# A change to a kernel

A Trainium2 kernel in raw Bass. Each change is traced through the code before it is run; then its result is given, and at the end why.

## The kernel

This version passes the check below. Parts that the changes do not touch are left out, as marked.

~~~python
from contextlib import ExitStack, contextmanager
import numpy as np
import concourse.bass as bass
from concourse import mybir
F32 = mybir.dt.float32
BF16 = mybir.dt.bfloat16
I32 = mybir.dt.int32
I16 = mybir.dt.int16
ALU = mybir.AluOpType
ACT = mybir.ActivationFunctionType
AX = mybir.AxisListType
P = 128
D = 64
DE = 16
T = 4
GE = T * P
SLOTS = 4
ATT = 2 * D + DE
REC = 82
# ... lines 20 to 27 left out
HEADS = 4
def at_least(eng, sem, value):
    if not isinstance(value, int) or value > 0:
        eng.wait_ge(sem, value)
def steps(eng, n, body, unroll=SLOTS, end=0, fill=None, filled=0):
    rounds = n // unroll
    assert n % unroll == 0 and rounds > 1 + end
    def one(r, with_fill):
        for k in range(unroll):
            body(r * unroll + k, k, r)
            if with_fill:
                fill(k, r)
    one(0, fill is not None and filled > 0)
    loop_fill = min(filled, rounds - end) if fill is not None else 1
    if loop_fill > 1:
        with eng.Fori(1, loop_fill) as r:
            one(r, True)
    if loop_fill < rounds - end:
        with eng.Fori(loop_fill, rounds - end) as r:
            one(r, False)
    for r in range(rounds - end, rounds):
        one(r, fill is not None and r < filled)
def before(g, k, r, by=1):
    return (g - by, (k - by) % SLOTS, r if k >= by else r - 1)
def after(g, k, r, unroll=SLOTS):
    return (g + 1, (k + 1) % unroll, r if k < unroll - 1 else r + 1)
def stage(f, lag, n, g, k, r, unroll=SLOTS):
    if not isinstance(g, int) or 0 <= g - lag < n:
        f(g - lag, (k - lag) % unroll, r + (k - lag) // unroll)
def pipeline(eng, n, body, late, unroll=SLOTS, fill=None, filled=0):
    steps(eng, n, body, unroll, end=1, fill=fill, filled=filled)
    for g in range(n, n + late):
        body(g, g % unroll, g // unroll)
# ... lines 61 to 82 left out
def bcast(ap, axis, n):
# ... lines 84 to 86 left out
    return a.broadcast_to(shape)
# ... lines 88 to 90 left out
    ROWS[_name] = slice(ROWS["_end"] if ROWS else 0, (ROWS["_end"] if ROWS else 0) + _n)
    ROWS["_end"] = ROWS[_name].stop
def program(nc, x, src, dst, ea16, ea64, rowvec, wtab0, w_e, wtab1, w2, wtab2, watt_e, wgru, bgru, w1, w3, out):
    N, E = x.shape[0], src.shape[0]
    NBLK = -(-N // P)
    NB = NBLK + NBLK % 2
# ... lines 97 to 102 stand in the diff
        def dram(name, shape, dt=F32):
            return nc.dram_tensor(name, shape, dt).ap()
        def sb_in(ctx, name, shape, dt=F32):
            return ctx.enter_context(nc.sbuf_tensor(name, shape, dt))
        def ps_in(ctx, name, shape, dt=F32):
            return ctx.enter_context(nc.psum_tensor(name, shape, dt))
        held = []
        def sem_in(ctx, name):
            held.append(nc.alloc_semaphore(name))
            return held[-1]
# ... lines 113 to 121 left out
        keyp = dram("keyp", (1 + E + PAD,), I32)
        srcp = dram("srcp", (E + PAD,), I32)
        key16 = dram("key16", (E + PAD,), I16)
        lastp = dram("lastp", (E + PAD,), I32)
        startp = dram("startp", (E + PAD,))
        eap = dram("eap", (E + PAD, DE))
        rec = dram("rec", (NG * GE, REC), I32)
        tab0 = dram("tab0", (NB * P, D))
        tab1 = dram("tab1", (NB * P, D))
# ... lines 131 to 136 stand in the diff
        identb = sb("identb", [P, P], BF16)
        iota_b = sb("iota_b", [P, P], BF16)
        pcol = sb("pcol", [P, 1])
        X = sb("X", [P, NB, D])
        H = sb("H", [P, NB, D])
        blk = sb("blk", [P, 2, NG], I32)
        base_node = sb("base_node", [P, 1, NG])
        goff = sb("goff", [P, NG], I32)
# ... lines 145 to 149 left out
        def lent(at, n, dt):
            per = 1 if dt is F32 or dt is I32 else 2
            return raw[:, 2 * at:2 * at + 2 * n // per].bitcast(dt)
        posf = lent((PTW - KEPT) // 2, EPP, F32)
# ... lines 154 to 164 left out
        with phase() as ctx:
# ... lines 166 to 170 left out
            s_id, s_x, s_fill, s_dma, s_ones, s_cast = (sem_in(ctx, n) for n in (
# ... lines 172 to 174 left out
            def _(pool):
                pool.memset(ident[:], 0.0).then_inc(s_id, 1)
                pool.wait_ge(s_id, 1)
                pool.affine_select(out=ident[:], in_=ident[:], compare_op=ALU.not_equal, fill=1.0, base=0,
                                   pattern=[[-1, P]], channel_multiplier=1).then_inc(s_id, 1)
                pool.iota(ii[:], [[1, P]], base=0, channel_multiplier=0).then_inc(s_id, 1)
                pool.iota(pi[:], [[0, 1]], base=0, channel_multiplier=1).then_inc(s_id, 1)
            @block.vector
            def _(dve):
# ... lines 184 to 188 left out
                dve.memset(ones[:], 1.0).then_inc(s_ones, 1)
# ... lines 190 to 193 left out
                dve.tensor_copy(identb[:], ident[:]).then_inc(s_cast, 1)
            @block.sync
            def _(sp):
                sp.dma_start(rows[:], rowvec.partition_broadcast(P)).then_inc(s_dma, 16)
                sp.wait_ge(s_x, 1)
                sp.dma_start(X[:, 0:NBLK - 1, :], x[0:P * (NBLK - 1), :].rearrange("(b p) d -> p b d", p=P)).then_inc(s_dma, 16)
                sp.dma_start(X[0:last_rows, NBLK - 1, :], x[P * (NBLK - 1):N, :]).then_inc(s_dma, 16)
                sp.dma_start(keyp[1:1 + E].rearrange("(a b) -> a b", a=16), dst.rearrange("(a b) -> a b", a=16)).then_inc(s_dma, 16)
                sp.dma_start(srcp[0:E].rearrange("(a b) -> a b", a=16), src.rearrange("(a b) -> a b", a=16)).then_inc(s_dma, 16)
                sp.wait_ge(s_fill, 4)
                sp.dma_start(keyp[1 + E:1 + E + PAD].rearrange("(p c) -> p c", p=P), fk[:, 0:8]).then_inc(s_dma, 16)
                sp.dma_start(keyp[0:1].rearrange("(p c) -> p c", p=1), fk[0:1, 0:1]).then_inc(s_dma, 16)
                sp.dma_start(srcp[E:E + PAD].rearrange("(p c) -> p c", p=P), fk[:, 8:16]).then_inc(s_dma, 16)
                sp.dma_start(eap[E:E + PAD, :].rearrange("(p c) d -> p (c d)", p=P), z16[:]).then_inc(s_dma, 16)
                sp.dma_start(lastp[E:E + PAD].rearrange("(p c) -> p c", p=P), fk[:, 0:8]).then_inc(s_dma, 16)
                sp.dma_start(startp[E:E + PAD].rearrange("(p c) -> p c", p=P), fk[:, 8:16].bitcast(F32)).then_inc(s_dma, 16)
                sp.dma_start(key16[E:E + PAD].rearrange("(p c) -> p c", p=P), fk16[:]).then_inc(s_dma, 16)
                sp.wait_ge(s_dma, 16 * 12)
        with phase() as ctx:
# ... lines 213 to 228 left out
            prevk = posf.bitcast(I32)
            nextk = raw[:, PTW - 2 * EPP:PTW].bitcast(I32)
# ... lines 231 to 238 left out
            digit = sb_in(ctx, "digit", [P, 1], I32)
            shift = sb_in(ctx, "shift", [P, 2])
            bound = sb_in(ctx, "bound", [P, 4])
            chunk = sb_in(ctx, "chunk", [P, 1], I32)
            firstk = sb_in(ctx, "firstk", [P, 1])
            begin = sb_in(ctx, "begin", [P, NR])
            small = [sb_in(ctx, f"small{o}", [P, 6, P]) for o in range(2)]
# ... lines 246 to 255 stand in the diff
            ps_f = ps_in(ctx, "ps_f", [P, 512])
            s_k, s_nb, s_gi, s_sel, s_pre, s_dv, s_rows, s_kk = (sem_in(ctx, n) for n in (
                "keys_landed", "neighbours_landed", "group_iota", "selectors", "prepared", "derived", "derived_stored", "keys_kept"))
            s_fr, s_chunk, s_piece, s_lb, s_ct = (sem_in(ctx, n) for n in (
                "first_keys_spread", "chunk_found", "chunk_gathered", "bounds_found", "counts_spread"))
            s_m1, s_sum, s_tot, s_sm, s_past, s_psg, s_tab = (sem_in(ctx, n) for n in (
                "block_mask", "column_sums", "prefix_sums", "table_steps", "past_ready", "group_sums", "group_sums_read"))
# ... lines 263 to 268 stand in the diff
            s_rz, s_rm, s_rec = (sem_in(ctx, n) for n in ("record_zeroed", "record_marked", "records_set"))
            n_rec = -(-NG * T // RUN)
            with nc.Block() as block:
                @block.sync
                def _(sp):
                    sp.dma_start(keys[0], dst.rearrange("(p c) -> p c", p=P)).then_inc(s_k, 16)
                    sp.dma_start(keys[1], src.rearrange("(p c) -> p c", p=P)).then_inc(s_k, 16)
                    sp.dma_start(prevk, keyp[0:E].rearrange("(p c) -> p c", p=P)).then_inc(s_nb, 16)
                    sp.dma_start(nextk, keyp[2:2 + E].rearrange("(p c) -> p c", p=P)).then_inc(s_nb, 16)
                    sp.wait_ge(s_dv, 5)
                    sp.dma_start(lastp[0:E].rearrange("(p c) -> p c", p=P), nextk).then_inc(s_rows, 16)
                    sp.dma_start(startp[0:E].rearrange("(p c) -> p c", p=P), posf).then_inc(s_rows, 16)
                    sp.dma_start(key16[0:E].rearrange("(p c) -> p c", p=P), key16s).then_inc(s_rows, 16)
                    sp.wait_ge(s_rows, 48)
                    sp.dma_start(eap[0:E, :].rearrange("(a b) d -> a (b d)", a=64), ea16.rearrange("(a b) d -> a (b d)", a=64)).then_inc(s_eap, 16)
                    sp.wait_ge(s_rm, 1)
                    places = rec.rearrange("(p r) c -> p r c", p=P)
# ... lines 286 to 296 stand in the diff
                        pool.wait_ge(s_sel, n)
                    pool.memset(sel_f[:], 0.0).then_inc(s_sel, 1)
                    pool.memset(own[:], 0.0).then_inc(s_sel, 1)
                    pool.memset(pick[:], 0.0).then_inc(s_sel, 1)
                    pool.memset(sub_f[:], -1.0).then_inc(s_sel, 1)
                    pool.wait_ge(s_sel, 4)
                    top_row = 3 * (BR - 1)
                    for d in range(3):
                        chosen(sel_f, BR, 3, -top_row - d, float(256 ** d), 5 + 2 * d)
                        chosen(own, BR, 3, -top_row - d, 1.0, 6 + 2 * d)
                    chosen(pick, BR, 3, -top_row, 1.0, 11)
                    pool.affine_select(out=sub_f[:], in_=sub_f[:], compare_op=ALU.is_ge, fill=0.0, base=0,
                                       pattern=[[-1, P]], channel_multiplier=1).then_inc(s_sel, 1)
# ... lines 310 to 318 left out
                def _(dve):
                    def chain_on(sem):
                        n = 0
                        def do(ins):
                            nonlocal n
                            n += 1
                            ins.then_inc(sem, 1)
                            dve.wait_ge(sem, n)
# ... lines 327 to 335 left out
                    dve.scalar_tensor_tensor(nextk, nextk.bitcast(F32), float(FAR), keys[0], ALU.mult, ALU.add).then_inc(s_dv, 1)
# ... lines 337 to 347 left out
                    dve.wait_ge(s_gi, 1)
# ... lines 349 to 360 left out
                    for i in range(NR):
# ... lines 362 to 366 left out
                        dve.tensor_tensor_scan(below[i][0:K3], ps_all[0:K3, 0:EPP], mask[0:K3, 0], 0.0, ALU.add, ALU.bypass).then_inc(s_tot, 1)
# ... lines 368 to 371 left out
                    dve.scalar_tensor_tensor(bound[:, 3:4], bound[:, 1:2], float(EPP), bound[:, 3:4], ALU.mult, ALU.add).then_inc(s_lb, 1)
                    dve.wait_ge(s_ct, 1)
                    for o in range(2):
                        c, gf, gend, pad, padsum, at = (small[o][:, k, :] for k in range(6))
                        if o == 0:
                            do(dve.tensor_copy(gf, ps_c[:, 0, :]))
                            do(dve.memset(c, 0.0))
                            do(dve.tensor_tensor(c[:, 0:P - 1], gf[:, 1:P], gf[:, 0:P - 1], ALU.subtract))
                        else:
                            do(dve.memset(c, 0.0))
                            do(dve.tensor_copy(c[:, 0:NBLK], ps_c[:, 1, 0:NBLK]))
                        do(dve.tensor_scalar(gf, c, float(GE - 1), None, ALU.add))
                        do(dve.tensor_copy(gi[:, o, :], gf))
                        do(dve.tensor_scalar(gi[:, o, :], gi[:, o, :], 9, None, ALU.arith_shift_right))
                        do(dve.tensor_copy(gf, gi[:, o, :]))
                        do(dve.tensor_tensor_scan(gend, gf, gf, 0.0, ALU.add, ALU.bypass))
                        do(dve.scalar_tensor_tensor(pad, gf, float(GE), c, ALU.mult, ALU.subtract))
                        do(dve.tensor_tensor(at, gend, gf, ALU.subtract))
# ... lines 390 to 396 stand in the diff
                        for c in range(NSL):
                            a, b = 512 * c, min(NG, 512 * c + 512)
                            nt += 1
                            dve.wait_ge(s_psg, nt)
                            at_least(dve, s_tab, nt - 1)
                            do(dve.tensor_scalar(fo[:, a:b], ps_g[:, nt % 2, 0:b - a], float(NB), None, ALU.min))
                            if o == 0:
                                do(dve.tensor_scalar(base_node[:, 0, a:b], fo[:, a:b], float(P), None, ALU.mult))
                            dve.tensor_copy(blk[:, o, a:b], fo[:, a:b]).then_inc(s_tab, 1)
                    dve.wait_ge(s_tab, 2 * NSL)
                    for c in range(NSL):
                        a, b = 512 * c, min(NG, 512 * c + 512)
                        nt += 1
                        dve.wait_ge(s_psg, nt)
# ... lines 411 to 417 stand in the diff
                                                    begin[0:K3, i:i + 1]))
                        whole = below[i].bitcast(I32)
                        do(dve.tensor_scalar(whole[0:K3], below[i][0:K3], begin[0:K3, i:i + 1], None, ALU.add))
                        do(dve.tensor_tensor(whole[0:K3], whole[0:K3], digit[0:K3, 0:1].broadcast_to([K3, EPP]), ALU.arith_shift_right))
                        do(dve.tensor_scalar(whole[0:K3], whole[0:K3], 255, None, ALU.bitwise_and))
# ... lines 423 to 425 left out
                    for i in range(NR):
# ... lines 427 to 431 left out
                        def kept(j, u):
                            b = j + BR * i
                            for h, cs in enumerate(halves):
# ... lines 435 to 437 left out
                                dve.copy_predicated(posf[:, x:y], mask[:, u, x:y].bitcast(I16), ps_all[:, x:y]).then_inc(s_place, 1)
# ... lines 439 to 445 left out
                def _(pe):
                    pe.wait_ge(s_pre, 1)
                    pe.matmul(ps_f[:, 0:P], firstk[:].broadcast_to([P, P]), ident[:], start=True, stop=True).then_inc(s_fr, 1)
                    for i in range(NR):
                        def column_sums(j, u):
# ... lines 451 to 453 left out
                            for a, b in chunks:
                                mm = pe.matmul(ps_all[0:K3, a:b], band[:, bass.ds(j * 3, K3)], mask[:, u, a:b],
                                               start=isinstance(j, int) and j == 0, stop=isinstance(j, int) and j == per[i] - 1)
                            mm.then_inc(s_sum, 1)
                        by_two(pe, per[i], column_sums)
                    pe.wait_ge(s_tot, NR)
                    for i in range(NR):
                        pe.matmul(ps_c[:, 1, BR * i:BR * i + per[i]], below[i][0:K3, EPP - 1:EPP].broadcast_to([K3, P]), pick[0:K3, 0:per[i]],
                                  start=True, stop=True)
                    pe.wait_ge(s_lb, 1)
                    pe.matmul(ps_c[:, 0, :], bound[:, 3:4].broadcast_to([P, P]), ident[:], start=True, stop=True).then_inc(s_ct, 1)
                    pe.wait_ge(s_past, 1)
                    nt = 0
                    for o, w in ((0, None), (1, None), (0, 1)):
                        for c in range(NSL):
                            a, b = 512 * c, min(NG, 512 * c + 512)
                            nt += 1
                            at_least(pe, s_tab, nt - 2)
# ... lines 472 to 477 stand in the diff
                            b = j + BR * i
                            pe.wait_ge(s_m2, b + 1)
                            for h, cs in enumerate(halves):
                                at_least(pe, s_place, b * len(halves) - (len(halves) - 1 - h))
                                for x, y in cs:
                                    pe.matmul(ps_all[:, x:y], sub[:], mask[:, u, x:y], start=True, stop=False)
                                    mm = pe.matmul(ps_all[:, x:y], sel[0:K3, bass.ds(j, 1)].broadcast_to([K3, P]), dig[i][0:K3, x:y], start=False, stop=True)
                                mm.then_inc(s_rank[h], 1)
                        by_two(pe, per[i], places)
        ACC = sb("ACC", [P, NB + 1, HEADS * (D // HEADS + 1)])
        def in_place_of_h(ctx, *buffers):
            views, used = [], 0
            lent = SLOTS * T * sum(width for _, width in buffers) <= NB * D
            for name, width in buffers:
                size = SLOTS * T * width
                views.append(H[:].rearrange("p b d -> p (b d)")[:, used:used + size].rearrange("p (k t c) -> p k t c", k=SLOTS, t=T)
                             if lent else sb_in(ctx, name, [P, SLOTS, T, width]))
# ... lines 495 to 498 left out
            def do(ins):
                nonlocal n
                n += 1
                ins.then_inc(sem, 1)
                eng.wait_ge(sem, n)
            return do
        def layer_input(layer):
            with phase() as ctx:
                st = sb_in(ctx, f"ln_stat{layer}", [P, 4, NB])
                epsc = sb_in(ctx, f"ln_eps{layer}", [P, 1])
                s_v, s_var, s_std = (sem_in(ctx, f"{n}{layer}") for n in ("ln_steps", "ln_var_ready", "ln_std_ready"))
# ... lines 510 to 530 left out
        def node_tables(layer, weights, width, n_gather, table, fold=False):
            n_pt = width - n_gather
            PT = PT2 if layer == 2 else PT1
            with phase() as ctx:
# ... lines 535 to 539 left out
                ps_t = ps_in(ctx, f"ps_t{layer}", [P, 2, 512])
                ps_w = ps_in(ctx, f"ps_w{layer}", [P, 2, 512])
                s_w, s_one, s_fold, s_hb, s_t, s_hT, s_mm, s_st, s_p0, s_r, s_p1, s_pt = (sem_in(ctx, f"{n}{layer}") for n in (
                    "weights_landed", "ones_row", "weights_folded", "block_copied", "block_turned", "turned_copied", "rows_ready", "rows_staged",
                    "first_part", "first_rest", "second_part", "rows_kept"))
                s_out = [sem_in(ctx, f"rows_stored{layer}_{k}") for k in range(2)]
                with nc.Block() as block:
# ... lines 547 to 557 left out
                    def _(dve):
                        dve.memset(hT[D:D + 1, :, :], 1.0).then_inc(s_one, 1)
                        if fold:
                            dve.wait_ge(s_w, 16)
                            dve.tensor_tensor(w[0:D, D:2 * D], w[0:D, D:2 * D], w[0:D, 0:D], ALU.subtract).then_inc(s_fold, 1)
# ... lines 563 to 565 left out
                        def keep(b, k, r):
                            dve.wait_ge(s_st, b + 1)
                            part = [PT[:, bass.ds(b, 1), i, 0:n_pt].rearrange("p a d -> p (a d)") for i in range(3)]
                            settle(dve)
                            dve.tensor_copy(part[0], ps_w[:, k, n_gather:width]).then_inc(s_p0, 1)
                            dve.wait_ge(s_p0, b + 1)
                            at_least(dve, s_pt, b)
                            dve.tensor_tensor(rest[:], ps_w[:, k, n_gather:width], part[0], ALU.subtract).then_inc(s_r, 1)
                            dve.wait_ge(s_r, b + 1)
                            settle(dve)
                            dve.tensor_copy(part[1], rest[:]).then_inc(s_p1, 1)
                            dve.wait_ge(s_p1, b + 1)
                            dve.tensor_tensor(part[2], rest[:], part[1], ALU.subtract).then_inc(s_pt, 1)
                        one_ahead(dve, NB, (copy, -1), (keep, 0))
                    @block.tensor
                    def _(pe):
# ... lines 582 to 584 left out
                        def body(b, k, r):
# ... lines 586 to 588 left out
                            pe.transpose(ps_t[0:D, k, 0:P], hb[:, k, :], ident[:]).then_inc(s_t, 1)
# ... lines 590 to 604 left out
        def attention(layer, order, table, heads, width, we, n_val):
            R = table.shape[1]
            PT = PT2 if layer == 2 else PT1
            VC = n_val // heads + 1
# ... lines 609 to 612 left out
            with phase() as ctx:
# ... lines 614 to 623 left out
                else:
                    rs = sbl("rs", [P, SLOTS, T, REC], I32)
# ... lines 626 to 629 left out
                if layer == 0:
                    G, oh, Gv = in_place_of_h(ctx, (f"G{layer}", R), (f"oh{layer}", P), (f"Gv{layer}", R))
                else:
                    G, oh = in_place_of_h(ctx, (f"G{layer}", R), (f"oh{layer}", P))
# ... lines 634 to 654 left out
                V = sbl("V", [P, T, heads, VC])
# ... lines 656 to 663 left out
                ps_a = ps_in(ctx, f"ps_a{layer}", [P, 512])
                zv = [ps_z[:, b, 0:tpb * width].rearrange("p (t c) -> p t c", t=tpb) for b in range(banks)]
                s_w, s_mi, s_eac = seml("ea_weights"), seml("maxima_set"), seml("ea_together")
                s_ld = [seml(f"edges_landed{k}_") for k in range(SLOTS)]
# ... lines 668 to 679 left out
                with nc.Block() as block:
# ... lines 681 to 725 left out
                    def _(dve):
# ... lines 727 to 735 left out
                        def onehot(g, k, r):
# ... lines 737 to 817 left out
                        def keep(g, k, r):
                            acc = ACC[:, bass.ds(blocks[0], 1), 0:heads * VC].rearrange("p a (h c) -> p (a h) c", h=heads)
                            dve.wait_ge(s_corr, g + 1)
                            at_least(dve, s_done, g)
                            dve.tensor_tensor(acc, acc, bcast(corr[:, k % 2], 2, VC), ALU.mult).then_inc(s_sc, 1)
                            dve.wait_ge(s_sc, g + 1)
                            dve.wait_ge(s_acc, g + 1)
                            dve.tensor_tensor(acc, acc, ps_a[:, 0:heads * VC].rearrange("p (h c) -> p h c", h=heads), ALU.add).then_inc(s_done, 1)
# ... lines 826 to 852 left out
                    def _(pe):
                        pe.wait_ge(s_w, 16 * T)
                        pe.wait_ge(s_sel, 1)
                        def turn(g, k, r):
# ... lines 857 to 859 left out
                            for t in range(T):
                                mm = pe.transpose(ps_oh[:, t, :], ohb[:, q, t, :], identb[:])
# ... lines 862 to 868 left out
                            mm = pe.transpose(ps_ea[0:T * DE, 0:P], ea[:, k], ident[:])
                            mm.then_inc(s_eaP, 1)
                        def turn_scores(g, k, r):
                            pe.wait_ge(s_lp, g + 1)
                            at_least(pe, s_lTc, g)
                            for t in range(T):
                                mm = pe.transpose(ps_lT[0:2 * heads, t * P:(t + 1) * P], lgp[:, t].rearrange("p a h -> p (a h)"), identb[:])
# ... lines 876 to 890 left out
                        def key_rows(g, k, r):
                            blk_g = pe.value_load(blk[0:1, order, bass.ds(g, 1)], min_val=0, max_val=NB)
                            pe.wait_ge(s_ohN, g + 1)
                            for t in range(T):
                                for i in range(3):
                                    mm = pe.matmul(zv[t // tpb][:, t % tpb, :], ohN[:, k, t, :], PT[:, bass.ds(blk_g, 1), i, 0:width].rearrange("p a c -> p (a c)"),
                                                   start=False, stop=(i == 2 and t % tpb == tpb - 1))
                            mm.then_inc(s_z, 1)
                        def edge_maxima(g, k, r):
# ... lines 900 to 902 left out
                            for t in range(T):
                                for i in range(2):
                                    mm = pe.matmul(ps_m[:, t * heads:(t + 1) * heads], ohN[:, k, t, :], mnp[:, i], start=(i == 0), stop=(i == 1))
# ... lines 906 to 993 left out
        def source_attention():
            U = AHEAD
            R, width, v0 = ATT + D, ATT, ATT
            VC = D + 1
            PT = PT2
            att = rows[:, ROWS["w_att2"]]
            tpb = T // 2
            with phase() as ctx:
# ... lines 1002 to 1045 left out
                with nc.Block() as block:
# ... lines 1047 to 1085 left out
                    def _(dve):
# ... lines 1087 to 1135 left out
                        def keep(g, k, r, b):
                            acc = ACC[:, bass.ds(b, 1), 0:VC].rearrange("p a c -> p (a c)")
                            dve.wait_ge(s_corr, g + 1)
                            dve.wait_ge(s_acc, g + 1)
                            at_least(dve, s_done, g)
                            settle(dve)
                            dve.scalar_tensor_tensor(acc, acc, corr[:, k % SLOTS:k % SLOTS + 1], ps_a[:, k % 2, 0:VC], ALU.mult, ALU.add).then_inc(s_done, 1)
# ... lines 1143 to 1161 left out
                    def _(pe):
# ... lines 1163 to 1174 left out
                        def key_rows(g, k, r):
                            blk_g = pe.value_load(blk[0:1, 1, bass.ds(g, 1)], min_val=0, max_val=NB)
                            pe.wait_ge(s_ohN, g + 1)
                            for t in range(T):
                                for i in range(3):
                                    mm = pe.matmul(zv[t // tpb][:, t % tpb, :], ohN[:, k % SLOTS].rearrange("n (p t) -> n t p", t=T)[:, t, :],
# ... lines 1181 to 1183 left out
                        def spread(g, k, r):
                            pe.wait_ge(s_hi, g + 1)
                            at_least(pe, s_mn, g)
                            for t in range(T):
                                mm = pe.matmul(lbv[:, t, :], hi[:, t:t + 1].broadcast_to([P, P]), identb[:], start=True, stop=True)
                            mm.then_inc(s_lb, 1)
                        def edge_maxima(g, k, r):
                            pe.wait_ge(s_mn, g + 1)
                            at_least(pe, s_d0, g)
                            for t in range(T):
                                mm = pe.matmul(ps_m[:, t:t + 1], ohN[:, k % SLOTS].rearrange("n (p t) -> n t p", t=T)[:, t, :], mn[:],
                                               start=True, stop=True)
                            mm.then_inc(s_me, 1)
                        def node_sums(g, k, r):
                            pe.wait_ge(s_oh, g + 1)
                            at_least(pe, s_done, g - 1)
                            for t in range(T):
                                mm = pe.matmul(ps_a[:, k % 2, 0:VC], oh[:, k % SLOTS, t, :], G[:, k % SLOTS, t, v0:R + 1],
# ... lines 1202 to 1223 left out
                    def _(act):
# ... lines 1225 to 1232 left out
                        def features(g, k, r):
# ... lines 1234 to 1327 left out
        def segment_max():
            with phase() as ctx:
# ... lines 1330 to 1338 left out
                zr = sb_in(ctx, "m_zr", [P, T, D])
                zT = sb_in(ctx, "m_zT", [D, GE])
                S = sb_in(ctx, "m_S", [D, 2, GE])
                Sx = sb_in(ctx, "m_Sx", [P, T, D + 1])
                ps_z = ps_in(ctx, "m_ps_z", [P, T, P])
                ps_t = ps_in(ctx, "m_ps_t", [P, GE])
                ps_m = ps_in(ctx, "m_ps_m", [P, GE])
                ps_s = ps_in(ctx, "m_ps_s", [P, T, P])
                ps_a = ps_in(ctx, "m_ps_a", [P, 512])
# ... lines 1348 to 1351 left out
                s_ld = [sem_in(ctx, f"m_edges_landed{k}") for k in range(SLOTS)]
# ... lines 1353 to 1355 left out
                PT = PT1
                filler = scatter_fill(ctx, 1, 2 * ROUNDS, (1,), (3,), (1,), NSTEP - 2 * ROUNDS)
                with nc.Block() as block:
# ... lines 1359 to 1392 left out
                    def _(dve):
                        dve.memset(Sx[:], 1.0).then_inc(s_one, 1)
                        def onehots(g, k, r):
                            dve.wait_ge(s_ld[k], (r + 1) * (16 * N_LOADS))
                            at_least(dve, s_kr, g - 1)
                            settle(dve)
                            dve.tensor_scalar(ohN[:, k % 2], row[:, k], base_node[:, 0, bass.ds(g, 1)], pcol[:],
                                              ALU.subtract, ALU.is_equal).then_inc(s_ohN, 1)
                        def last_edges(g, k, r):
                            at_least(dve, s_ohL, g)
                            dve.tensor_scalar(lol[:], last[:, k], base_node[:, 0, bass.ds(g, 1)], None, ALU.subtract).then_inc(s_lol, 1)
# ... lines 1404 to 1417 left out
                        def add(g, k, r):
# ... lines 1419 to 1421 left out
                            dve.tensor_tensor(z[:], ps_z[:, :, 0:D], G[:, k], ALU.add).then_inc(s_z, 1)
                        def keep(g, k, r):
                            blk_g = dve.value_load(blk[0:1, 0, bass.ds(g, 1)], min_val=0, max_val=NB)
                            acc = ACC[:, bass.ds(blk_g, 1), 0:D + 1].rearrange("p a c -> p (a c)")
                            dve.wait_ge(s_acc, g + 1)
                            at_least(dve, s_done, g)
                            dve.tensor_tensor(acc, acc, ps_a[:, 0:D + 1], ALU.add).then_inc(s_done, 1)
# ... lines 1429 to 1438 left out
                    def _(pe):
                        pe.wait_ge(s_w, 16)
                        def turn_hidden(g, k, r):
                            pe.wait_ge(s_zr, g + 1)
                            at_least(pe, s_zT, g)
                            settle(pe)
                            for t in range(T):
                                mm = pe.transpose(ps_t[0:D, :].rearrange("d (p t) -> d t p", t=T)[:, t, :], zr[:, t, :], ident[:])
                            mm.then_inc(s_tp, 1)
                        def messages(g, k, r):
# ... lines 1449 to 1452 left out
                        def key_rows(g, k, r):
                            blk_g = pe.value_load(blk[0:1, 0, bass.ds(g, 1)], min_val=0, max_val=NB)
                            pe.wait_ge(s_ohN, g + 1)
                            at_least(pe, s_z, g)
                            for t in range(T):
                                for i in range(3):
                                    mm = pe.matmul(ps_z[:, t, 0:D], ohN[:, k % 2].rearrange("n (p t) -> n t p", t=T)[:, t, :], PT[:, bass.ds(blk_g, 1), i, 0:D].rearrange("p a c -> p (a c)"),
                                                   start=(i == 0), stop=(i == 2))
                            mm.then_inc(s_kr, 1)
                        def turn_scanned(g, k, r):
# ... lines 1463 to 1466 left out
                            for t in range(T):
                                mm = pe.transpose(ps_s[:, t, 0:D], S[:, q, :].rearrange("d (p t) -> d t p", t=T)[:, t, :], ident[0:D, 0:D])
                            mm.then_inc(s_st, 1)
                        def values(g, k, r):
# ... lines 1471 to 1473 left out
                            for t in range(T):
                                mm = pe.matmul(ps_a[:, 0:D + 1], ohL[:, k, t, :], Sx[:, t, :], start=(t == 0), stop=(t == T - 1))
                            mm.then_inc(s_acc, 1)
# ... lines 1477 to 1484 left out
                    def _(act):
                        act.wait_ge(s_one, 1)
                        def hidden_turned(g, k, r):
                            act.wait_ge(s_tp, g + 1)
                            at_least(act, s_msg, g)
                            act.copy(zT[:], ps_t[0:D, :]).then_inc(s_zT, 1)
                        def scanned(g, k, r):
                            act.wait_ge(s_st, g + 1)
                            at_least(act, s_acc, g)
                            act.copy(Sx[:, :, 0:D], ps_s[:, :, 0:D]).then_inc(s_Sx, 1)
                        def relu(g, k, r):
                            act.wait_ge(s_z, g + 1)
                            at_least(act, s_tp, g)
                            act.activation(zr[:], z[:], ACT.Relu).then_inc(s_zr, 1)
                        def body(*at):
                            stage(hidden_turned, 1, NG, *at)
                            stage(scanned, 2, NG, *at)
                            stage(relu, 0, NG, *at)
# ... lines 1503 to 1509 stand in the diff
                lo = sb_in(ctx, "g_lo", [P, T])
# ... lines 1511 to 1548 stand in the diff
                            at_least(dve, s_acc, g - 1)
                            for t in range(T):
                                ins = dve.tensor_scalar(oh[:, q, t, :], iota_b[:], lo[:, t:t + 1], None, ALU.is_equal)
                            ins.then_inc(s_oh, 1)
                            dve.wait_ge(s_g[k], (r + 1) * (16 * T))
                            dve.wait_ge(s_e, g + 1)
# ... lines 1555 to 1575 stand in the diff
                        def relu(g, k, r):
                            act.wait_ge(s_z, g + 1)
# ... lines 1578 to 1598 stand in the diff
                small = sb_in(ctx, "b_small", [P, 4, D])
                valid = sb_in(ctx, "b_valid", [P, 2])
                junk = sb_in(ctx, "b_junk", [P, P])
                epsc = sb_in(ctx, "b_eps", [P, 1])
                ps = ps_in(ctx, "b_ps", [P, 2, 512])
                s_v, s_sum, s_tot, s_std0, s_std, s_pre, s_gelu = (sem_in(ctx, "b_" + n) for n in (
                    "steps", "sums_ready", "totals", "var_ready", "std_ready", "pre_gelu", "gelu"))
                O, Q = room[:, 0:NB, 0:D], room[:, 0:NB, D:2 * D]
                OL = room[:, NBLK - 1, 0:D]
                acc = ACC[:, 0:NB, :].rearrange("p b (h c) -> p b h c", h=HEADS)
                C = D // HEADS
                with nc.Block() as block:
                    @block.vector
                    def _(dve):
                        do = chain(dve, s_v)
                        do(dve.memset(epsc[:], 1e-5))
                        do(dve.tensor_tensor_reduce(junk[:], ident[:], iota_n[:], 1.0, 0.0, ALU.mult, ALU.add, valid[:, 0:1]))
                        do(dve.tensor_scalar(valid[:, 1:2], valid[:, 0:1], float(last_rows), None, ALU.is_lt))
                        do(dve.tensor_scalar(rd[:], acc[:, :, :, C], 1e-16, None, ALU.add))
# ... lines 1618 to 1624 left out
                        dve.tensor_reduce(small[:, 0], O.rearrange("p b d -> p d b"), AX.X, ALU.add).then_inc(s_sum, 1)
# ... lines 1626 to 1632 left out
                        dve.tensor_reduce(small[:, 2], Q.rearrange("p b d -> p d b"), AX.X, ALU.add).then_inc(s_sum, 1)
                        dve.wait_ge(s_tot, 2)
                        dve.tensor_scalar(small[:, 3], ps[:, 1, 0:D], 1.0 / N, None, ALU.mult).then_inc(s_std0, 1)
# ... lines 1636 to 1644 left out
                    def _(pe):
                        for i in range(2):
                            pe.wait_ge(s_sum, i + 1)
                            pe.matmul(ps[:, i, 0:D], ones[:], small[:, 2 * i], start=True, stop=True).then_inc(s_tot, 1)
                    @block.scalar
                    def _(act):
                        act.wait_ge(s_std0, 1)
                        act.activation(small[:, 0], small[:, 3], ACT.Sqrt, bias=epsc[:]).then_inc(s_std, 1)
                        act.wait_ge(s_pre, 1)
                        act.activation(Q, O, ACT.Gelu).then_inc(s_gelu, 1)
        def finish_max():
            with phase() as ctx:
                s_v = sem_in(ctx, "x_steps")
# ... lines 1658 to 1665 left out
        def finish_gru():
            with phase() as ctx:
# ... lines 1668 to 1676 left out
                ps_t = ps_in(ctx, "r_ps_t", [P, 2, 512])
                ps_w = ps_in(ctx, "r_ps_w", [P, 2, 512])
                (s_w, s_v, s_cp, s_t, s_hmT, s_mm, s_rz, s_t1, s_pre, s_n, s_d1, s_d2, s_d3, s_d4, s_d5, s_x) = (sem_in(ctx, "r_" + q) for q in (
# ... lines 1680 to 1753 left out
        def finish_gine():
            DD = 2 * D
            with phase() as ctx:
# ... lines 1757 to 1764 left out
                ps_t = ps_in(ctx, "f_ps_t", [P, 2, 512])
# ... lines 1766 to 1770 left out
                with nc.Block() as block:
# ... lines 1772 to 1780 left out
                    def _(dve):
# ... lines 1782 to 1789 left out
                        def keep(b, k, r):
                            dve.wait_ge(s_mm, b + 1)
                            settle(dve)
                            dve.tensor_copy(room[:, bass.ds(b, 1), 0:DD].rearrange("p a d -> p (a d)"), ps_w[:, k, 0:DD]).then_inc(s_y, 1)
# ... lines 1794 to 1931 left out
~~~

## The check

Each version is built for the chip and then run in the instruction-level simulator with its race detector on. The run must end, and the outputs must be finite and agree with the reference within bounds. A version can fail by a data race, a semaphore race, a deadlock, NaN or inf, wrong values, a read of memory that it has not written, or a refusal by the build. The simulator fills memory that was never written with NaN and refuses most reads of bytes that still belong to an earlier tile.

## Change 1, to the kernel above

~~~diff
--- before.py
+++ after.py
@@ -97,6 +97,8 @@
     assert E % (P * SORT_T) == 0 and NB < P and D == x.shape[1]
     NG = (E + NBLK * (GE - 1)) // GE
     NG = -(-NG // AHEAD) * AHEAD
+    NT = (E + NBLK * (P - 1)) // P
+    NT = -(-NT // (SLOTS * T)) * (SLOTS * T)
     EPP = E // P
     last_rows = N - P * (NBLK - 1)
     with ExitStack() as top:
@@ -131,6 +133,7 @@
         tab2 = dram("tab2", (NB * P, ATT + D))
         tab3 = dram("tab3", (NB * P, D))
         keyc = dram("keyc", (NG * GE,), BF16)
+        tiles = dram("tiles", (2, NT), I32)
         ident = sb("ident", [P, P])
         iota_n = sb("iota_n", [P, P])
         ones = sb("ones", [P, P])
@@ -246,10 +249,10 @@
             gi = sb_in(ctx, "gi", [P, 2, P], I32)
             cols = sb_in(ctx, "cols", [P, 2, 2])
             jd = sb_in(ctx, "jd", [P, P])
-            giota_i = sb_in(ctx, "giota_i", [P, NG], I32)
-            giota = sb_in(ctx, "giota", [P, NG])
-            past = sb_in(ctx, "past", [P, 2, NG])
-            fo = sb_in(ctx, "fo", [P, NG])
+            giota_i = sb_in(ctx, "giota_i", [P, max(NG, 512)], I32)
+            giota = sb_in(ctx, "giota", [P, max(NG, 512)])
+            past = sb_in(ctx, "past", [P, 2, max(NG, 512)])
+            fo = sb_in(ctx, "fo", [P, max(NG, 512)])
             ps_all = ps_in(ctx, "ps_all", [P, 3584])
             ps_c = ps_all[:, 0:2 * P].rearrange("p (o b) -> p o b", o=2)
             ps_g = ps_all[:, 512:1536].rearrange("p (k c) -> p k c", k=2)
@@ -263,6 +266,11 @@
             s_dig, s_m2, s_place = (sem_in(ctx, n) for n in ("digits", "place_mask", "places_kept"))
             s_rank = [sem_in(ctx, f"places_{h}") for h in range(len(halves))]
             s_eap = sem_in(ctx, "features_copied")
+            tcol = sb_in(ctx, "tcol", [P, 2])
+            ti = sb_in(ctx, "ti", [P, 2, 2, 512], I32)
+            ps_t = ps_all[:, 1536:2560].rearrange("p (k c) -> p k c", k=2)
+            NTS = -(-NT // 512)
+            s_tp, s_tsum, s_ti, s_tst = (sem_in(ctx, n) for n in ("tile_blocks_past", "tile_sums", "tile_rows", "tile_rows_stored"))
             NSL = -(-NG // 512)
             RUN = min(80, NB * D // REC)
             rinit = H[:].rearrange("p b d -> p (b d)")[:, 0:RUN * REC].bitcast(I32).rearrange("p (r c) -> p r c", c=REC)
@@ -286,11 +294,17 @@
                     for r in range(0, NG * T, RUN):
                         m = min(RUN, NG * T - r)
                         sp.dma_start(places[:, r:r + m, :], rinit[:, 0:m, :]).then_inc(s_rec, 16)
+                    for c in range(NTS):
+                        a, b = 512 * c, min(NT, 512 * c + 512)
+                        sp.wait_ge(s_ti, c + 1)
+                        for o in range(2):
+                            sp.dma_start(tiles[o:o + 1, a:b], ti[0:1, c % 2, o, 0:b - a]).then_inc(s_tst, 16)
                     sp.wait_ge(s_rec, 16 * n_rec)
                     sp.wait_ge(s_eap, 16)
+                    sp.wait_ge(s_tst, 32 * NTS)
                 @block.gpsimd
                 def _(pool):
-                    pool.iota(giota_i[:], [[1, NG]], base=0, channel_multiplier=0).then_inc(s_gi, 1)
+                    pool.iota(giota_i[:], [[1, max(NG, 512)]], base=0, channel_multiplier=0).then_inc(s_gi, 1)
                     def chosen(tile, j, step, base, value, n):
                         pool.affine_select(out=tile[:], in_=tile[:], compare_op=ALU.not_equal, fill=value, base=base,
                                            pattern=[[step, j]], channel_multiplier=1).then_inc(s_sel, 1)
@@ -390,7 +404,7 @@
                         do(dve.tensor_scalar(at, at, float(GE), None, ALU.mult))
                         do(dve.tensor_tensor_reduce(jd[:], gend, ident[:], 1.0, 0.0, ALU.mult, ALU.add, cols[:, o, 0:1]))
                         do(dve.tensor_tensor_reduce(jd[:], pad, ident[:], 1.0, 0.0, ALU.mult, ALU.add, cols[:, o, 1:2]))
-                        do(dve.tensor_scalar(past[:, o, :], giota[:], cols[:, o, 0:1], None, ALU.is_ge))
+                        do(dve.tensor_scalar(past[:, o, 0:NG], giota[:, 0:NG], cols[:, o, 0:1], None, ALU.is_ge))
                     dve.memset(jd[:], 1.0).then_inc(s_past, 1)
                     nt = 0
                     for o in range(2):
@@ -411,7 +425,29 @@
                         do(dve.scalar_tensor_tensor(fo[:, a:b], giota[:, a:b], float(GE), ps_g[:, nt % 2, 0:b - a], ALU.mult, ALU.subtract))
                         do(dve.tensor_scalar(fo[:, a:b], fo[:, a:b], float(E), None, ALU.min))
                         dve.tensor_copy(goff[:, a:b], fo[:, a:b]).then_inc(s_tab, 1)
-                    at = small[1][:, 5, :]
+                    c, gf, gend, pad, padsum, at = (small[1][:, k, :] for k in range(6))
+                    do(dve.tensor_scalar(padsum, c, float(P - 1), None, ALU.add))
+                    do(dve.tensor_copy(gi[:, 0, :], padsum))
+                    do(dve.tensor_scalar(gi[:, 0, :], gi[:, 0, :], 7, None, ALU.arith_shift_right))
+                    do(dve.tensor_copy(padsum, gi[:, 0, :]))
+                    do(dve.tensor_tensor_scan(gend, padsum, padsum, 0.0, ALU.add, ALU.bypass))
+                    do(dve.scalar_tensor_tensor(pad, gf, float(T), padsum, ALU.mult, ALU.subtract))
+                    do(dve.tensor_tensor_reduce(jd[:], gend, ident[:], 1.0, 0.0, ALU.mult, ALU.add, tcol[:, 0:1]))
+                    do(dve.tensor_tensor_reduce(jd[:], pad, ident[:], 1.0, 0.0, ALU.mult, ALU.add, tcol[:, 1:2]))
+                    dve.wait_ge(s_tab, 3 * NSL)
+                    for c in range(NTS):
+                        a, b = 512 * c, min(NT, 512 * c + 512)
+                        q, m = c % 2, b - a
+                        at_least(dve, s_tsum, c - 1)
+                        dve.tensor_scalar(past[:, q, 0:m], giota[:, 0:m], float(a), tcol[:, 0:1], ALU.add, ALU.is_ge).then_inc(s_tp, 1)
+                        dve.wait_ge(s_tsum, c + 1)
+                        at_least(dve, s_tst, 32 * (c - 1))
+                        do(dve.tensor_scalar(ti[:, q, 0, 0:m], ps_t[:, 0, 0:m], float(NB), None, ALU.min))
+                        at_least(dve, s_ti, c)
+                        do(dve.scalar_tensor_tensor(fo[:, 0:m], giota[:, 0:m], float(a), ps_t[:, 1, 0:m], ALU.add, ALU.add))
+                        do(dve.tensor_scalar(fo[:, 0:m], fo[:, 0:m], float(P), float((NG * T - 1) * P), ALU.mult, ALU.min))
+                        dve.tensor_copy(ti[:, q, 1, 0:m], fo[:, 0:m]).then_inc(s_ti, 1)
+                    dve.wait_ge(s_ti, NTS)
                     for i in range(NR):
                         n = per[i]
                         do(dve.tensor_tensor_reduce(jd[0:K3, 0:n], at[0:K3, BR * i:BR * i + n], own[0:K3, 0:n], 1.0, 0.0, ALU.mult, ALU.add,
@@ -472,6 +508,12 @@
                             lhs = ones[:] if w is None else cols[:, 0, 1:2].broadcast_to([P, P])
                             pe.matmul(ps_g[:, nt % 2, 0:b - a], lhs, past[:, o, a:b], start=True, stop=True).then_inc(s_psg, 1)
                     pe.wait_ge(s_tab, 3 * NSL)
+                    for c in range(NTS):
+                        m = min(NT, 512 * c + 512) - 512 * c
+                        pe.wait_ge(s_tp, c + 1)
+                        at_least(pe, s_ti, c)
+                        pe.matmul(ps_t[:, 0, 0:m], ones[:], past[:, c % 2, 0:m], start=True, stop=True)
+                        pe.matmul(ps_t[:, 1, 0:m], tcol[:, 1:2].broadcast_to([P, P]), past[:, c % 2, 0:m], start=True, stop=True).then_inc(s_tsum, 1)
                     pe.wait_ge(s_dig, NR)
                     for i in range(NR):
                         def places(j, u):
@@ -1503,7 +1545,9 @@
                         filler.first(act)
                         pipeline(act, NG, body, 2, fill=lambda k, r: filler.keys(act, k, r), filled=filler.rounds - 1)
         def segment_sum():
+            NGT = NT // T
             with phase() as ctx:
+                tab = lent(0, 2 * NT, I32).rearrange("p (o n) -> p o n", o=2)
                 rs = sb_in(ctx, "g_rs", [P, SLOTS, T, REC], I32)
                 ea = rs[:].bitcast(F32)[:, :, :, EA64:EA64 + D]
                 G = sb_in(ctx, "g_G", [P, SLOTS, T, D])
@@ -1511,38 +1555,44 @@
                 oh = sb_in(ctx, "g_oh", [P, 2, T, P])
                 z = sb_in(ctx, "g_z", [P, 2, T, D])
                 zr = sb_in(ctx, "g_zr", [P, 2, T, D])
-                ps_a = ps_in(ctx, "g_ps_a", [P, 2, 512])
+                ps_a = ps_in(ctx, "g_ps_a", [P, 2, T, P])
                 ps_e = ps_in(ctx, "g_ps_e", [P, 2, 512])
-                s_lo, s_oh, s_e, s_z, s_zr, s_acc, s_done = (sem_in(ctx, "g_" + n) for n in (
-                    "local_key", "onehot", "features_moved", "rows_added", "messages", "group_sums", "group_done"))
+                s_tab, s_lo, s_oh, s_e, s_z, s_zr, s_acc, s_done = (sem_in(ctx, "g_" + n) for n in (
+                    "tables", "local_key", "onehot", "features_moved", "rows_added", "messages", "tile_sums", "tile_done"))
                 s_ld = [sem_in(ctx, f"g_edges_landed{k}") for k in range(SLOTS)]
                 s_g = [sem_in(ctx, f"g_gathered{k}") for k in range(SLOTS)]
                 with nc.Block() as block:
                     @block.sync
                     def _(sp):
+                        for o in range(2):
+                            sp.dma_start(tab[0:1, o, :], tiles[o:o + 1, :]).then_inc(s_tab, 16)
+                        sp.wait_ge(s_tab, 32)
                         def body(g, k, r):
                             at_least(sp, s_e, g - SLOTS + 1)
                             at_least(sp, s_lo, g - SLOTS + 1)
                             settle(sp)
                             at_least(sp, s_g[k], r * (16 * T))
                             settle(sp)
-                            sp.dma_start(rs[:, k], rec[bass.ds(g * GE, GE), :].rearrange("(p t) c -> p t c", p=P)).then_inc(s_ld[k], 16)
-                        steps(sp, NG, body)
+                            for t in range(T):
+                                e = sp.value_load(tab[0:1, 1, bass.ds(g * T + t, 1)], min_val=0, max_val=(NG * T - 1) * P)
+                                sp.dma_start(rs[:, k, t, :], rec[bass.ds(e, P), :]).then_inc(s_ld[k], 16)
+                        steps(sp, NGT, body)
                     @block.gpsimd
                     def _(pool):
                         def body(g, k, r):
                             at_least(pool, s_z, g - SLOTS + 1)
-                            pool.wait_ge(s_ld[k], (r + 1) * 16)
+                            pool.wait_ge(s_ld[k], (r + 1) * (16 * T))
                             settle(pool)
                             for t in range(T):
                                 pool.indirect_dma_start(G[:, k, t, :], None, tab3,
                                                         bass.IndirectOffsetOnAxis(ap=rs[:, k, t, 1:2], axis=0)).then_inc(s_g[k], 16)
-                        steps(pool, NG, body)
+                        steps(pool, NGT, body)
                     @block.vector
                     def _(dve):
+                        dve.wait_ge(s_tab, 32)
                         def group(g, k, r):
                             q = k % 2
-                            dve.wait_ge(s_ld[k], (r + 1) * 16)
+                            dve.wait_ge(s_ld[k], (r + 1) * (16 * T))
                             at_least(dve, s_oh, g)
                             dve.tensor_copy(lo[:], rs[:, k, :, 0]).then_inc(s_lo, 1)
                             dve.wait_ge(s_lo, g + 1)
@@ -1555,21 +1605,23 @@
                             at_least(dve, s_zr, g - 1)
                             dve.tensor_tensor(z[:, q], ps_e[:, q, 0:T * D].rearrange("p (t d) -> p t d", t=T), G[:, k], ALU.add).then_inc(s_z, 1)
                         def keep(g, k, r):
-                            blk_g = dve.value_load(blk[0:1, 1, bass.ds(g, 1)], min_val=0, max_val=NB)
-                            acc = ACC[:, bass.ds(blk_g, 1), 0:D].rearrange("p a c -> p (a c)")
-                            dve.wait_ge(s_acc, g + 1)
-                            at_least(dve, s_done, g)
-                            dve.tensor_tensor(acc, acc, ps_a[:, k % 2, 0:D], ALU.add).then_inc(s_done, 1)
+                            for t in range(T):
+                                blk_t = dve.value_load(tab[0:1, 0, bass.ds(g * T + t, 1)], min_val=0, max_val=NB)
+                                acc = ACC[:, bass.ds(blk_t, 1), 0:D].rearrange("p a c -> p (a c)")
+                                if t == 0:
+                                    dve.wait_ge(s_acc, g + 1)
+                                at_least(dve, s_done, g * T + t)
+                                dve.tensor_tensor(acc, acc, ps_a[:, k % 2, t, 0:D], ALU.add).then_inc(s_done, 1)
                         def body(g, k, r):
                             group(g, k, r)
                             if not (isinstance(g, int) and g == 0):
                                 keep(g - 1, (k - 1) % SLOTS, r if k else r - 1)
-                        steps(dve, NG, body)
-                        keep(NG - 1, SLOTS - 1, NG // SLOTS - 1)
+                        steps(dve, NGT, body)
+                        keep(NGT - 1, SLOTS - 1, NGT // SLOTS - 1)
                     @block.scalar
                     def _(act):
                         def features(g, k, r):
-                            act.wait_ge(s_ld[k], (r + 1) * 16)
+                            act.wait_ge(s_ld[k], (r + 1) * (16 * T))
                             at_least(act, s_z, g - 1)
                             settle(act)
                             act.copy(ps_e[:, k % 2, 0:T * D].rearrange("p (t d) -> p t d", t=T), ea[:, k]).then_inc(s_e, 1)
@@ -1578,21 +1630,21 @@
                             at_least(act, s_acc, g - 1)
                             act.activation(zr[:, k % 2], z[:, k % 2], ACT.Relu).then_inc(s_zr, 1)
                         def body(*at):
-                            stage(features, -1, NG, *at)
-                            stage(relu, 0, NG, *at)
+                            stage(features, -1, NGT, *at)
+                            stage(relu, 0, NGT, *at)
                         features(0, 0, 0)
-                        pipeline(act, NG, body, 0)
+                        pipeline(act, NGT, body, 0)
                     @block.tensor
                     def _(pe):
                         def body(g, k, r):
                             q = k % 2
                             pe.wait_ge(s_oh, g + 1)
                             pe.wait_ge(s_zr, g + 1)
-                            at_least(pe, s_done, g - 1)
-                            for t in range(T):
-                                mm = pe.matmul(ps_a[:, q, 0:D], oh[:, q, t, :], zr[:, q, t, :], start=(t == 0), stop=(t == T - 1))
+                            at_least(pe, s_done, g * T - T)
+                            for t in range(T):
+                                mm = pe.matmul(ps_a[:, q, t, 0:D], oh[:, q, t, :], zr[:, q, t, :], start=True, stop=True)
                             mm.then_inc(s_acc, 1)
-                        steps(pe, NG, body)
+                        steps(pe, NGT, body)
         def finish_gat():
             with phase() as ctx:
                 rd = sb_in(ctx, "b_rd", [P, NB, HEADS])
~~~

### Trace

1. Hunks in order.
   - `NT` is added: padded tile count, a multiple of 16.
   - DRAM `tiles` (2, NT) is added.
   - `giota_i`, `giota`, `past` and `fo` widen to `max(NG, 512)`.
   - `tcol`, `ti`, `ps_t` (columns 1536:2560 of `ps_all`), `NTS` and semaphores `s_tp`, `s_tsum`, `s_ti`, `s_tst` are added.
   - SP stores `ti` chunks, with a final wait `32 * NTS`. The iota widens and the `past` slice is cut to NG.
   - DVE builds a tile table. PE adds two matmuls per chunk.
   - `segment_sum` gets `tab` in `raw`, T loads per group, `NGT` groups, `ps_a` as [P, 2, T, P], and one ACC add per tile.

2. Sizes. `-(-NT // (SLOTS * T)) * (SLOTS * T)` makes NT a multiple of 16, so `NGT = NT // T` is a multiple of 4 and `n % unroll == 0` holds. N and E are not printed. With E = 160000 and NBLK = 79, NT = ceil(170033/128) = 1329, rounded to 1344, so NTS = 3. With E = 80000, NT is about 704 and NTS = 2. NTS therefore depends on unseen numbers.

3. Is the table arithmetic right? For block count c, `padsum` becomes (c+127)>>7 tiles. `gend` is the running tile total. `pad = gf*T - padsum` is the number of unused tiles in the block's groups. Take counts 600 and 100: groups 2 and 1, tiles 5 and 1, ends 5 and 6, pads 3 and 3. Tile 5 sees one end passed, hence block 1 and offset 5+3 = 8 tiles = row 1024, which is where group 2 starts. Correct. After all ends, all 128 partitions count and `min` gives NB, the spare ACC row. The row offset is capped at `(NG*T-1)*P`, so the P-row read ends at NG*GE.

4. Do the reused `small[1]` rows still hold what is needed? `c` is row 0 and `gf` row 1, both last written in pass o = 1. `at`, row 5, is untouched by the new lines, so the later places code reads the same `at`. `gend` and `pad` are overwritten only after their `cols` reductions, which `do` waits for.

5. `past` and `giota`. PE's last old read of `past` is certified by `s_psg`, and DVE then waits `s_tab, 3 * NSL`. In chunk 0, `past[:, 0]` is written and `s_tp` = 1. Chunk 2 waits `s_tsum` >= 1, so chunk 0's matmuls have finished. `s_tsum` has one producer in order. The line copying `giota_i` to `giota` is left out; whether it covers 512 columns when NG is smaller cannot be read here.

6. PSUM. `ps_t[:, 0]` is bank 3 and `ps_t[:, 1]` bank 4, each written by its own start/stop matmul. PE for chunk c waits `s_ti` >= c, which follows both DVE reads of chunk c-1. DVE reads after `s_tsum` >= c+1, attached to the second matmul, and matmuls complete in order. The later places matmuls follow `s_dig`; DVE reaches that work only after `dve.wait_ge(s_ti, NTS)`. The operands are legal: one PSUM input per DVE instruction and at most 512 fp32 columns.

7. `fo`. Chunk c overwrites it after `at_least(dve, s_ti, c)`, so the previous conversion into `ti` has completed. This closes.

8. Now `ti`, double buffered by q = c % 2. The reader is SP's pair of DMAs, all incrementing the single `s_tst`. The reuse guard is `at_least(dve, s_tst, 32 * (c - 1))`. For c = 0 and 1 it is void and the slots are fresh. At c = 2 it demands 32 before rewriting slot 0. Which increments exist by then? Chunk 0's two DMAs give 32. Chunk 1's two DMAs are issued after `sp.wait_ge(s_ti, 2)`, and DVE has already raised `s_ti` to 2 at the end of chunk 1. SP does not wait for chunk 0's completion between the pairs. So up to four DMAs are in flight on one semaphore.

9. Can the wait be met without chunk 0 being finished? The Trainium skill's DMA page says completion is not FIFO per issuing engine, and that two in-flight DMAs sharing a semaphore can satisfy a threshold meant for the older one. Here early increments of chunk 1's stores can fill the count of 32 while chunk 0's `o = 1` store may still be reading `ti[0:1, 0, 1, ...]`. DVE then rewrites slot 0. Nothing else orders the two: `s_ti` and `s_tsum` say nothing of DMA completion. The printed code elsewhere splits its ring semaphores by slot (`s_ld[k]`, `s_g[k]`, `s_out`). This needs NTS >= 3.

10. `segment_sum` SP side. `tab[0:1, o, :]` is filled by two DMAs and both SP and DVE wait for the full 32. Slot k gets four loads per trip, waited as `(r + 1) * (16 * T)` by Pool, DVE and ACT. The next trip's loads wait for `s_e`, `s_lo` and `s_g[k]`, so a slot's semaphore never mixes rounds. `lent(0, 2 * NT, I32)` takes 4*NT two-byte elements at the start of `raw`; the owners of those bytes are in lines left out. The printed `segment_sum` has no PT use.

11. Accumulation. PE for g waits `g*T - T`: g = 0 and 1 pass, g = 2 waits 4, meaning group 0's four adds are done and its bank is free. Each tile's columns are their own group, so clearing bits across the bank harms nothing. DVE's `at_least(dve, s_done, g * T + t)` serializes the ACC adds. The last `keep(NGT - 1, ...)` completes 4*NGT adds.

12. Row order changed from `(p t)` to 128 consecutive rows per tile. `lo`, the gather index and `ea` all come from the same `rs[:, k, t]`, so the one-hot and the messages agree.

13. Weighing. Arithmetic, PSUM use and the final phase wait `32 * NTS` hold. The remaining fault is step 8's threshold, which differing DMA increments can meet whenever three or more table chunks exist. The `H` lending test and the 3584-column `ps_all` suggest a large graph, so NTS >= 3 is more likely than not, but it is not proven. The forecast is a semaphore race on `s_tst`; the accompanying overwrite of `ti` would be its memory side. If NTS is at most 2, the version should pass.

Verdict before the run: it fails with a semaphore race (chance of passing: 42 in 100).

### Result

The version failed with a semaphore race.

~~~text
SemaphoreRace: DVE (I-543) waits for semaphore $129 tile_rows_stored >= 32, which can be met by SP (I-178) (incremented it to 16), SP (I-179) (incremented it to 32) and also by SP (I-181) (incremented it to 48), SP (I-182) (incremented it to 64): on hardware the wait may pass after either.
~~~

## Trying a fix

Steps 8 and 9 found it: DVE (I-543) is the wait for 32 on `tile_rows_stored`; SP (I-178), (I-179) store chunk 0 and (I-181), (I-182) chunk 1. SP must see each pair complete before issuing the next; this also keeps later chunks' thresholds exact.

~~~diff
--- before.py
+++ after.py
@@ -298,4 +298,5 @@
                         a, b = 512 * c, min(NT, 512 * c + 512)
                         sp.wait_ge(s_ti, c + 1)
+                        at_least(sp, s_tst, 32 * c)
                         for o in range(2):
                             sp.dma_start(tiles[o:o + 1, a:b], ti[0:1, c % 2, o, 0:b - a]).then_inc(s_tst, 16)
~~~

Before chunk c is stored, `s_tst` must hold all `32 * c` increments of earlier chunks, so chunk 1's pair is ordered after the increments that DVE counts. SP's own wait has no later stores to confuse it, and the final total is unchanged. No cycle arises, since earlier stores need nothing from later chunks. The remaining risk is a hidden fault afterwards, in the left-out copy of `giota` or the bytes lent to `tab`; neither can be read here. Chance of passing: 83 in 100.

The patched version passed the check.

The pass confirms that making SP wait for `32 * c` closes the race on `s_tst`, and it shows no second fault; the patched version was not run on a chip. The patch cures the fault but adds more order than needed: stores of two chunks no longer overlap. "SP must see each pair complete" is too strong, since one semaphore per slot of `ti` would also do. The rest of the change stands.

## Why change 1 failed

The Trainium skill's DMA page decides the case: completion is not FIFO per issuing engine, and two DMAs in flight on one semaphore can together meet a wait meant for the earlier one, hence its rule of one semaphore per in-flight slot. An uncounted increment is harmless if ordered after the wait or after the counted increments; here it was neither. Nothing protected these lines before: the change brought them in. By that page a chip could store wrong table rows too (not run).

The trace in hindsight. The forecast was right, by the right cause: steps 8 and 9 decided it. Step 2 is false in "ceil(170033/128) = 1329, rounded to 1344": the code floors, giving 1328, already a multiple of 16; NTS stays 3 for that assumed graph. Step 2's sizes and step 13's hint from the `H` lending test and `ps_all` were guesses. The result does not give N or E, but it settles what mattered: a DVE wait for 32 arises only at c = 2, so NTS is at least 3. Step 5's `giota` copy and step 10's owners of `raw` rest on lines left out; the patched version's pass speaks for both in the simulator only.

To carry over. When a change adds a buffer of several slots that DMAs read or fill, check whether a wait's threshold can be filled by another slot's DMAs on the same semaphore that are ordered neither after the wait nor after the increments it counts, and from which trip that wait first becomes positive.
